# A change to a kernel

A Trainium2 kernel in Tile for eight cores. Each change is traced through the code before it is run; then its result is given, and at the end why.

## The inputs

From the reference program:

~~~python
kernel_name = 'mk_seq_preln_d1_jaxref_r4_01d07f'
~~~

The reference program's inputs, by name, type and shape, before any split over the cores:

~~~text
L0_attn_x: bfloat16 [16, 512, 256]
L0_attn_W_in: bfloat16 [768, 256]
L0_attn_W_out: bfloat16 [256, 384]
L0_attn_A_log: bfloat16 [384, 8]
L0_attn_B: bfloat16 [384, 8]
L0_attn_C: bfloat16 [384, 8]
L0_attn_ln_in_g: bfloat16 [256]
L0_attn_ln_in_b: bfloat16 [256]
L0_attn_ln_out_g: bfloat16 [256]
L0_attn_ln_out_b: bfloat16 [256]
L0_ffn_w1: bfloat16 [8, 1024, 256]
L0_ffn_w2: bfloat16 [8, 256, 512]
L0_ffn_router_w: bfloat16 [8, 256]
~~~

## The kernel

This version passes the check below.

~~~python
from concourse import mybir
import concourse.bass as bass
from concourse.dve_ops import TENSOR_MUL_SAT
from concourse.libnrt import PhysicalAddress
from concourse.replica_groups import get_dma_mask_from_physical, logical_to_physical_core_id
F32 = mybir.dt.float32
BF = mybir.dt.bfloat16
FH = mybir.dt.float16
U16 = mybir.dt.uint16
I32 = mybir.dt.int32
OP = mybir.AluOpType
AF = mybir.ActivationFunctionType
AX = mybir.AxisListType
D = 256
DI = 384
NG = 24
YS = 64.0
EPS = 1e-5
LN001 = -4.605170185988091
LN09 = -0.10536051565782628
TANH5 = 0.9999092042625951
def input_shard_spec():
    return {"L0_attn_x": (("core_a", "core_b", "hbm"), None, None)}
def kernel(tc, ins, outs):
    nc = tc.nc
    v, s, g, t = nc.vector, nc.scalar, nc.gpsimd, nc.tensor
    out = outs[0]
    x_d = ins["L0_attn_x"][:, :, :].flatten_outer_dims()
    with (
        tc.sbuf_pool(name="cst", bufs=1) as cp,
        tc.sbuf_pool(name="wrk", bufs=2) as wp,
        tc.psum_pool(name="ps", bufs=1) as pp,
    ):
        fctx = tc.sbuf_pool(name="front", bufs=1)
        fp = fctx.__enter__()
        keep = ("big", "every", "x2", "xb", "z2", "pos", "pw", "cnt0", "cnt1", "cnt2", "cnt3", "ixs0", "ixs1", "ixs2", "ixs3", "idb", "idh", "fin", "woutT", "gof",
                "rwT", "jr", "jm", "neghalf", "tri", "ones", "sel16", "e256", "rmp")
        def ct(shape, dt, name):
            return (cp if name in keep else fp).tile(shape, dt, name=name, tag=name)
        x = ct([128, 8, D], BF, "x")
        xv = x_d.rearrange("(c j) d -> c j d", j=8)
        nc.sync.dma_start(x[:, 0:4, :], xv[:, 0:4, :])
        nc.sync.dma_start(x[:, 4:8, :], xv[:, 4:8, :])
        winT = ct([128, 2, 768], BF, "winT")
        nc.sync.dma_start_transpose(winT[:], ins["L0_attn_W_in"][:, :])
        woutT = ct([128, 3, D], BF, "woutT")
        nc.sync.dma_start_transpose(woutT[:], ins["L0_attn_W_out"][:, :])
        big = ct([128, 5, 8192], FH, "big")
        w1v = [big[:, q, :].bitcast(BF).rearrange("p (e k f) -> p e k f", e=4, k=2) for q in (0, 2)]
        w2T = big[:, 4, :].bitcast(BF).rearrange("p (e m d) -> p e m d", e=8, m=4)
        for e in range(8):
            nc.sync.dma_start_transpose(w1v[e // 4][:, e % 4, :, :], ins["L0_ffn_w1"][e])
            nc.sync.dma_start_transpose(w2T[:, e, :, :], ins["L0_ffn_w2"][e])
        every = ct([128, 4, 8, 512], BF, "every")
        evf = every[:].rearrange("p q r f -> p (q r f)")
        def yv(q, a, n):
            return big[:, q, a : a + n]
        par = ct([16, 3, NG, 8], BF, "par")
        for i, n in enumerate(("L0_attn_A_log", "L0_attn_B", "L0_attn_C")):
            s.dma_start(par[:, i, :, :], ins[n][:, :].rearrange("(g p) d -> p g d", p=16))
        gb = ct([128, 2, 2], BF, "gb")
        for i, n in enumerate(("L0_attn_ln_in_g", "L0_attn_ln_in_b")):
            s.dma_start(gb[:, i, :], ins[n][:].rearrange("(k p) -> p k", p=128))
        rw = ct([8, D], BF, "rw")
        s.dma_start(rw[:], ins["L0_ffn_router_w"][:, :])
        gob = ct([128, 2, D], BF, "gob")
        for i, n in enumerate(("L0_attn_ln_out_g", "L0_attn_ln_out_b")):
            s.dma_start(gob[:, i, :], ins[n][:].unsqueeze(0).to_broadcast([128, D]))
        ramp = ct([128, 128], F32, "ramp")
        g.iota(ramp[:], [[1, 128]], base=0, channel_multiplier=-1, allow_small_or_imprecise_dtypes=True)
        idh = ct([128, 128], FH, "idh")
        v.tensor_scalar(idh[:], ramp[:], 0.0, None, OP.is_equal)
        idb = ct([128, 128], BF, "idb")
        v.tensor_scalar(idb[:], ramp[:], 0.0, None, OP.is_equal)
        neghalf = ct([128, 8], F32, "neghalf")
        v.memset(neghalf[:], -0.5)
        gbf = ct([128, 2, 2], F32, "gbf")
        v.tensor_copy(gbf[:], gb[:])
        st1 = ct([128, 8, 6], F32, "st1")
        mv1 = ct([128, 8, 2], F32, "mv1")
        vv = ct([128, 8], F32, "vv")
        r1 = ct([128, 8], F32, "r1")
        nm1 = ct([128, 8], F32, "nm1")
        for j in range(8):
            v.bn_stats(st1[:, j, :], x[:, j, :])
            v.bn_aggr(mv1[:, j, :], st1[:, j, :])
            if j % 4 == 3:
                hs = slice(j - 3, j + 1)
                v.tensor_scalar(vv[:, hs], mv1[:, hs, 1], 1.0 + EPS, EPS * EPS, OP.mult, OP.add)
                g.tensor_tensor(r1[:, hs], vv[:, hs], neghalf[:, hs], OP.pow)
                v.scalar_tensor_tensor(nm1[:, hs], mv1[:, hs, 0], -1.0, r1[:, hs], OP.mult, OP.mult)
        xh = yv(3, 6144, 2048).rearrange("p (j d) -> p j d", j=8)
        for j in range(8):
            if j % 2:
                s.activation(xh[:, j, :], x[:, j, :], AF.Identity, scale=r1[:, j : j + 1], bias=nm1[:, j : j + 1])
            else:
                v.tensor_scalar(xh[:, j, :], x[:, j, :], r1[:, j : j + 1], nm1[:, j : j + 1], OP.mult, OP.add)
        xnT = yv(1, 6144, 2048).rearrange("p (k j c) -> p k j c", k=2, j=8)
        for h in range(2):
            for k in range(2):
                pT = pp.tile([128, 4, 128], FH, name="pT", tag="dy"[(h + k) % 2])
                for jj4 in range(4):
                    t.transpose(pT[:, jj4, :], xh[:, 4 * h + jj4, k * 128 : (k + 1) * 128], idh[:])
                o = xnT[:, k, 4 * h : 4 * h + 4, :]
                if h == 0:
                    s.activation(o, pT[:], AF.Identity, scale=gbf[:, 0, k : k + 1], bias=gbf[:, 1, k : k + 1])
                else:
                    v.tensor_scalar(o, pT[:], gbf[:, 0, k : k + 1], gbf[:, 1, k : k + 1], OP.mult, OP.add)
        r3 = ramp[:].rearrange("q (a b) -> q a b", b=16)
        eq = ct([128, 8, 16], F32, "eq")
        v.tensor_scalar(eq[:], r3, 0.0, None, OP.is_equal)
        dlt = ct([128, 16], F32, "dlt")
        v.tensor_reduce(dlt[:], eq[:].rearrange("q a b -> q b a"), AX.X, OP.add)
        jm = ct([128, 8], F32, "jm")
        v.tensor_reduce(jm[:], eq[:], AX.X, OP.add)
        jr = ct([128, 8], F32, "jr")
        g.iota(jr[:], [[1, 8]], base=0, channel_multiplier=0, allow_small_or_imprecise_dtypes=True)
        jj = ct([128, 8], F32, "jj")
        jcol = ct([128, 1], F32, "jcol")
        v.tensor_tensor(jj[:], jm[:], jr[:], OP.mult)
        v.tensor_reduce(jcol[:], jj[:], AX.X, OP.add)
        sg = ct([128, 8], F32, "sg")
        v.memset(sg[:], 1.0)
        v.memset(sg[:, 1::2], -1.0)
        ram2 = ct([128, 15, 16], F32, "ram2")
        g.iota(ram2[:], [[-16, 15], [1, 16]], base=112, channel_multiplier=-1, allow_small_or_imprecise_dtypes=True)
        eqr = ct([128, 15, 16], FH, "eqr")
        v.tensor_scalar(eqr[:], ram2[:], 0.0, None, OP.is_equal)
        sgp = ct([128, 1], F32, "sgp")
        v.tensor_tensor(jj[:], jm[:], sg[:], OP.mult)
        v.tensor_reduce(sgp[:], jj[:], AX.X, OP.add)
        m7 = ct([128, 1], F32, "m7")
        v.tensor_scalar(m7[:], jcol[:], -1.0, 7.0, OP.mult, OP.add)
        jp1 = ct([128, 8], F32, "jp1")
        v.tensor_scalar(jp1[:], jr[:], 1.0, None, OP.add)
        tri = ct([128, 128], BF, "tri")
        v.tensor_scalar(tri[:], ramp[:], 0.0, None, OP.is_gt)
        ones = ct([128, 128], BF, "ones")
        v.memset(ones[:], 1.0)
        sel16 = ct([128, 128], F32, "sel16")
        v.tensor_copy(sel16[:].rearrange("c (a b) -> c a b", b=16), dlt[:].unsqueeze(1).to_broadcast([128, 8, 16]))
        e256 = ct([128, 8], F32, "e256")
        v.tensor_scalar(e256[:], jr[:], 256.0, -1.0, OP.mult, OP.add)
        rmp = ct([128, 256], FH, "rmp")
        g.iota(rmp[:], [[1, 256]], base=0, channel_multiplier=0, allow_small_or_imprecise_dtypes=True)
        sel = ct([16, 128], BF, "sel")
        v.tensor_copy(sel[:].rearrange("p (j q) -> p j q", q=16), idb[0:16, 0:16].unsqueeze(1).to_broadcast([16, 8, 16]))
        pA = pp.tile([128, 512], F32, name="pA", tag="g0")
        pB = pp.tile([128, 512], F32, name="pB", tag="g1")
        pf = par[:].rearrange("p i g d -> p (i g d)")
        t.matmul(pA[:, 0:384], sel[:], pf[:, 0:384], start=True, stop=True)
        t.matmul(pB[:, 0:192], sel[:], pf[:, 384:576], start=True, stop=True)
        lnd = ct([128, NG, 8], F32, "lnd")
        v.tensor_scalar(lnd[:].rearrange("q g d -> q (g d)"), pA[:, 0:192], LN001, 0.0, OP.max, OP.min)
        v.tensor_scalar(lnd[:], lnd[:], LN09, None, OP.add)
        bw = ct([128, NG, 8], F32, "bw")
        wv = ct([128, NG, 8], F32, "wv")
        s.activation(bw[:].rearrange("q g d -> q (g d)"), pA[:, 192:384], AF.Copy, scale=0.1 * YS)
        v.tensor_tensor(wv[:].rearrange("q g d -> q (g d)"), bw[:].rearrange("q g d -> q (g d)"), pB[:, 0:192], OP.mult)
        def dmul(eng, dst, vals, msk):
            return eng.tensor_tensor(
                dst.rearrange("q g (a p) -> q (g a) p", p=16),
                vals[:].rearrange("q g a -> q (g a)").unsqueeze(2).to_broadcast([128, NG * 8, 16]),
                msk[:].unsqueeze(1).to_broadcast([128, NG * 8, 16]),
                OP.mult,
            )
        dltL = ct([128, 16], F32, "dltL")
        v.tensor_scalar(dltL[:], dlt[:], sgp[:], -1.0, OP.mult, OP.mult)
        eL = ct([128, NG, 8], F32, "eL")
        s.activation(eL[:], lnd[:], AF.Exp, scale=m7[:])
        Lm = yv(1, 0, 3072).rearrange("p (g c) -> p g c", g=NG)
        dmul(g, Lm, eL, dltL)
        tmp = ct([128, NG, 8], F32, "tmp")
        lnds = ct([128, NG], F32, "lnds")
        wds = ct([128, NG], F32, "wds")
        jmb = jm[:].unsqueeze(1).to_broadcast([128, NG, 8])
        v.tensor_tensor(tmp[:], lnd[:], jmb, OP.mult)
        v.tensor_reduce(lnds[:], tmp[:], AX.X, OP.add)
        v.tensor_tensor(tmp[:], wv[:], jmb, OP.mult)
        v.tensor_reduce(wds[:], tmp[:], AX.X, OP.add)
        e3 = ct([128, NG, 8], F32, "e3")
        v.tensor_tensor(e3[:], lnds[:].unsqueeze(2).to_broadcast([128, NG, 8]), jp1[:].unsqueeze(1).to_broadcast([128, NG, 8]), OP.mult)
        s.activation(e3[:], e3[:], AF.Exp)
        d8 = ct([128, NG], F32, "d8")
        v.tensor_copy(d8[:], e3[:, :, 7])
        D8 = evf[:, 0:3072].bitcast(FH).rearrange("p (g c) -> p g c", g=NG)
        s.activation(D8, d8[:].unsqueeze(2).to_broadcast([128, NG, 128]), AF.Copy)
        v.memset(D8.rearrange("q g (b c) -> q g b c", b=2)[:, :, :, 0], 0.0)
        v.tensor_tensor(e3[:], e3[:], wds[:].unsqueeze(2).to_broadcast([128, NG, 8]), OP.mult)
        sgn = ct([128, 8], F32, "sgn")
        v.tensor_scalar(sgn[:], sg[:], -1.0, None, OP.mult)
        v.tensor_tensor(e3[:], e3[:], sgn[:].unsqueeze(1).to_broadcast([128, NG, 8]), OP.mult)
        W3 = yv(1, 3072, 3072).rearrange("p (g c) -> p g c", g=NG)
        w3_ins = dmul(g, W3, e3, dlt)
        ek = ct([128, NG, 8], F32, "ek")
        s.activation(ek[:], lnd[:], AF.Exp, scale=jcol[:])
        v.tensor_tensor(ek[:], ek[:], wv[:], OP.mult)
        kv = ct([128, NG], F32, "kv")
        v.tensor_reduce(kv[:], ek[:], AX.X, OP.add)
        kf = ct([128, NG], FH, "kf")
        v.tensor_scalar(kf[:], kv[:], sgp[:], None, OP.mult)
        pk = pp.tile([128, 8, NG], F32, name="pk", tag="u1")
        for a in range(8):
            t.matmul(pk[:, a, :], eqr[:, 7 - a : 15 - a, :].rearrange("q a b -> q (a b)"), kf[:], start=True, stop=True)
        kv2 = ct([128, NG, 8], F32, "kv2")
        v.tensor_copy(kv2[:].rearrange("q g a -> q a g"), pk[:])
        Km = yv(3, 0, 3072).rearrange("p (g c) -> p g c", g=NG)
        dmul(v, Km, kv2, dlt)
        om = ct([128, NG, 8], F32, "om")
        s.activation(om[:], lnd[:], AF.Exp)
        ab = ct([128, NG, 8], F32, "ab")
        s.activation(ab[:], bw[:], AF.Abs)
        aw = ct([128, NG, 8], F32, "aw")
        s.activation(aw[:], wv[:], AF.Abs)
        sc = ct([128, NG], F32, "sc")
        fl = ct([128, NG, 9], BF, "fl")
        bad = ct([1, 1], I32, "bad")
        def check_clips():
            g.tensor_scalar(om[:], om[:], -1.0, 1.0, OP.mult, OP.add)
            v.reciprocal(om[:], om[:])
            g.tensor_tensor(ab[:], ab[:], om[:], OP.mult)
            g.tensor_scalar(fl[:, :, 0:8], ab[:], 10.0 * 0.1 * YS, None, OP.is_gt)
            g.tensor_tensor(aw[:], aw[:], om[:], OP.mult)
            v.tensor_reduce(sc[:], aw[:], AX.X, OP.add)
            g.tensor_scalar(fl[:, :, 8], sc[:], YS, None, OP.is_gt)
            pfl = pp.tile([1, 216], F32, name="pfl", tag="y")
            t.matmul(pfl[:], ones[:, 0:1], fl[:].rearrange("q g d -> q (g d)"), start=True, stop=True)
            cntb = ct([1, 1], F32, "cntb")
            v.tensor_reduce(cntb[:], pfl[:], AX.X, OP.add)
            v.tensor_scalar(bad[:], cntb[:], 1.0, None, OP.min)
        pR = pp.tile([128, 2, 8], BF, name="pR", tag="u0")
        rwT = ct([128, 2, 8], BF, "rwT")
        for k in range(2):
            t.transpose(pR[:, k, :], rw[:, k * 128 : (k + 1) * 128], idb[0:8, 0:8])
        v.tensor_copy(rwT[:], pR[:])
        gof = ct([128, D], F32, "gof")
        v.tensor_copy(gof[:], gob[:, 0, :])
        X = evf[:, 6144:9216].bitcast(FH).rearrange("p (g j c) -> p g j c", g=NG, j=8)
        T = evf[:, 9216:12288].bitcast(FH).rearrange("p (g j c) -> p g j c", g=NG, j=8)
        xT = yv(3, 3072, 3072).rearrange("p (g c) -> p g c", g=NG)
        Z = ct([128, 8, NG, 16], FH, "Z")
        def inproj(blk):
            gs = slice(8 * blk, 8 * blk + 8)
            for off in (0, 384):
                for hj in range(2):
                    ps = pp.tile([128, 4, 128], F32, name="ps", tag="%s%d" % ("gu"[off // 384], hj))
                    for i in range(4):
                        for k in range(2):
                            t.matmul(
                                ps[:, i, :], xnT[:, k, 4 * hj + i, :],
                                winT[:, k, off + 128 * blk : off + 128 * blk + 128], start=(k == 0), stop=(k == 1),
                            )
                    i_ = ps[:].rearrange("c j (g p) -> c g j p", p=16)
                    if off == 0:
                        v.tensor_scalar(X[:, gs, 4 * hj : 4 * hj + 4, :], i_, 5.0, -5.0, OP.min, OP.max)
                    else:
                        s.activation(T[:, gs, 4 * hj : 4 * hj + 4, :], i_, AF.Tanh)
            Tf = T[:, gs].rearrange("c g j p -> c (g j p)")
            v.tensor_scalar(Tf, Tf, TANH5, -TANH5, OP.min, OP.max)
            pT2 = pp.tile([128, 8, 128], FH, name="pT2", tag="d")
            for gg in range(8):
                t.transpose(pT2[:, gg, :], X[:, 8 * blk + gg, :, :].rearrange("c j p -> c (j p)"), idh[:])
            s.activation(xT[:, gs, :], pT2[:], AF.Copy)
        def ssm(q):
            pu = pp.tile([128, 512], F32, name="pu", tag="a%d" % (q % 2))
            for gg in range(4):
                gi = q * 4 + gg
                t.matmul(pu[:, gg * 128 : gg * 128 + 128], Lm[:, gi, :], xT[:, gi, :], start=True, stop=True)
            S = wp.tile([128, 513], FH, name="S", tag="S")
            v.tensor_tensor_scan(
                S[:, 1:513], D8[:, q * 4 : q * 4 + 4, :].rearrange("q g c -> q (g c)"), pu[:], 0.0, OP.mult, OP.add,
            )
            v.memset(S[:, 0:512].rearrange("q (a c) -> q a c", c=64)[:, :, 0], 0.0)
            py = pp.tile([128, 512], F32, name="py", tag=("y", "u1")[q % 2])
            for gg in range(4):
                gi = q * 4 + gg
                t.matmul(py[:, gg * 128 : gg * 128 + 128], xT[:, gi, :], Km[:, gi, :], start=True, stop=False)
                t.matmul(py[:, gg * 128 : gg * 128 + 128], S[:, gg * 128 : gg * 128 + 128], W3[:, gi, :], start=False, stop=True)
            v.tensor_tensor(
                Z[:, :, q * 4 : q * 4 + 4, :].rearrange("c j g p -> c g j p"),
                py[:].rearrange("c (g j p) -> c g j p", g=4, j=8), T[:, q * 4 : q * 4 + 4, :, :], OP.mult,
            )
        def stepwise():
            xs = yv(1, 0, 6144).rearrange("p (j g b c) -> p j g b c", j=8, g=6, b=2)[0:16]
            dec = ct([16, NG, 8], F32, "dec")
            s.activation(dec[:], lnd[0:16], AF.Exp)
            v.tensor_scalar(dec[:], dec[:], -1.0, None, OP.mult)
            b01 = ct([16, NG, 8], F32, "b01")
            v.tensor_scalar(b01[:], par[:, 1], 0.1, None, OP.mult)
            cf = ct([16, NG, 8], F32, "cf")
            v.tensor_copy(cf[:], par[:, 2])
            hst = ct([16, 6, 2, 8], F32, "hst")
            inc = ct([16, 6, 2, 8], F32, "inc")
            yst = ct([16, 6, 2], F32, "yst")
            for gq in range(4):
                gs = slice(6 * gq, 6 * gq + 6)
                for j in range(8):
                    nc.sync.dma_start(out=xs[:, j].rearrange("p g b c -> p g (b c)"), in_=xT[16 * j : 16 * j + 16, gs, :])
                v.memset(hst[:], 0.0)
                def over_b(w):
                    return w[:, gs, :].unsqueeze(2).to_broadcast([16, 6, 2, 8])
                with tc.For_i(0, 64, 1) as i:
                    for j in range(8):
                        xj = xs[:, j, :, :, bass.ds(i, 1)]
                        v.tensor_tensor(inc[:], xj.to_broadcast([16, 6, 2, 8]), over_b(b01), OP.mult)
                        v.tensor_tensor(hst[:], hst[:], over_b(dec), OP.mult)
                        v.tensor_tensor(hst[:], hst[:], inc[:], OP.add)
                        v.tensor_scalar(hst[:], hst[:], 5.0, -5.0, OP.min, OP.max)
                        v.tensor_tensor(inc[:], hst[:], over_b(cf), OP.mult)
                        v.tensor_reduce(yst[:], inc[:], AX.X, OP.add)
                        v.tensor_scalar(yst[:], yst[:], 5.0, -5.0, OP.min, OP.max)
                        v.tensor_scalar(xj, yst[:].unsqueeze(3), YS, None, OP.mult)
                for j in range(8):
                    nc.sync.dma_start(out=xT[16 * j : 16 * j + 16, gs, :], in_=xs[:, j].rearrange("p g b c -> p g (b c)"))
            for q in range(6):
                pyt = pp.tile([128, 4, 128], FH, name="pyt", tag="y")
                for gg in range(4):
                    t.transpose(pyt[:, gg, :], xT[:, 4 * q + gg, :], idh[:])
                v.tensor_tensor(
                    Z[:, :, q * 4 : q * 4 + 4, :].rearrange("c j g p -> c g j p"),
                    pyt[:].rearrange("c g (j p) -> c g j p", p=16), T[:, q * 4 : q * 4 + 4, :, :], OP.mult,
                )
        for blk in range(3):
            inproj(blk)
            ssm(2 * blk)
            ssm(2 * blk + 1)
        with tc.issue_after(w3_ins.ins if hasattr(w3_ins, "ins") else w3_ins):
            check_clips()
        flag = nc.values_load(
            bad[0:1, 0:1], min_val=0, max_val=1, skip_runtime_bounds_check_because="a count clamped to 1",
        )
        with tc.If(flag > 0):
            stepwise()
        xb = ct([128, 8, D], F32, "xb")
        with tc.issue_after(w3_ins.ins if hasattr(w3_ins, "ins") else w3_ins):
            g.tensor_tensor(xb[:], x[:], gob[:, 1, :].unsqueeze(1).to_broadcast([128, 8, D]), OP.add)
            for a, b in ((12288, 16384), (3072, 6144)):
                g.memset(evf[:, a:b], 0.0)
        x2 = xb
        z2 = ct([128, 8, D], FH, "z2")
        pos = ct([128, 8, 8], F32, "pos")
        pw = ct([128, 8, 2], F32, "pw")
        cnt = [ct([1, 16], I32, "cnt%d" % h) for h in range(2)]
        ixs = [ct([128, 33], U16, "ixs%d" % h) for h in range(4)]
        for h in range(4):
            v.memset(ixs[h][:, 32:33], 0)
        def wt(shape, dt, name):
            return wp.tile(shape, dt, name=name, tag=name)
        def bc(ap, shape):
            return ap.to_broadcast(shape)
        def attn_out(h):
            js = [2 * h, 2 * h + 1]
            oc = wt([128, 2, D], F32, "oc")
            po = pp.tile([128, 2, D], F32, name="po", tag="gu"[h % 2] + "0")
            for i, j in enumerate(js):
                pz = pp.tile([128, 3, 128], FH, name="pz", tag="a%d" % (j % 2))
                for k in range(3):
                    t.transpose(pz[:, k, :], Z[:, j, 8 * k : 8 * k + 8, :].rearrange("c g p -> c (g p)"), idh[:])
                zT = wt([128, 3, 128], FH, "zT")
                s.activation(zT[:], pz[:], AF.Copy)
                for k in range(3):
                    t.matmul(po[:, i, :], zT[:, k, :], woutT[:, k, :], start=(k == 0), stop=(k == 2))
            v.tensor_scalar(oc[:], po[:], 5.0 * YS, -5.0 * YS, OP.min, OP.max)
            st = wt([128, 2, 6], F32, "st")
            mv = wt([128, 2, 2], F32, "mv")
            for i in range(2):
                v.bn_stats(st[:, i, :], oc[:, i, :])
                v.bn_aggr(mv[:, i, :], st[:, i, :])
            va = wt([128, 2], F32, "va")
            v.tensor_scalar(va[:], mv[:, :, 1], EPS * YS * YS, None, OP.add)
            ro = wt([128, 2], F32, "ro")
            g.tensor_tensor(ro[:], va[:], neghalf[:, 0:2], OP.pow)
            st2 = wt([128, 2, 6], F32, "st2")
            mv2 = wt([128, 2, 2], F32, "mv2")
            nm = wt([128, 2], F32, "nm")
            v.scalar_tensor_tensor(nm[:], mv[:, :, 0], -1.0, ro[:], OP.mult, OP.mult)
            for i in range(2):
                s.activation(oc[:, i, :], oc[:, i, :], AF.Identity, scale=ro[:, i : i + 1], bias=nm[:, i : i + 1])
            g.tensor_tensor(oc[:], oc[:], gof[:].unsqueeze(1).to_broadcast([128, 2, D]), OP.mult)
            x2h = x2[:, 2 * h : 2 * h + 2, :]
            v.tensor_tensor(x2h, oc[:], x2h, OP.add)
            for i, j in enumerate(js):
                v.bn_stats(st2[:, i, :], x2[:, j, :])
                v.bn_aggr(mv2[:, i, :], st2[:, i, :])
            va2 = wt([128, 2], F32, "va2")
            v.tensor_scalar(va2[:], mv2[:, :, 1], EPS, None, OP.add)
            r2 = wt([128, 2], F32, "r2")
            g.tensor_tensor(r2[:], va2[:], neghalf[:, 0:2], OP.pow)
            nm2 = wt([128, 2], F32, "nm2")
            v.scalar_tensor_tensor(nm2[:], mv2[:, :, 0], -1.0, r2[:], OP.mult, OP.mult)
            pz2 = pp.tile([128, 2, 2, 128], FH, name="pz2", tag="dy"[h % 2])
            for i, j in enumerate(js):
                s.activation(z2[:, j, :], x2[:, j, :], AF.Identity, scale=r2[:, i : i + 1], bias=nm2[:, i : i + 1])
                for k in range(2):
                    t.transpose(pz2[:, i, k, :], z2[:, j, k * 128 : k * 128 + 128], idh[:])
            z2T = wt([128, 2, 2, 128], FH, "z2T")
            s.activation(z2T[:], pz2[:], AF.Copy)
            if h % 2 == 0:
                pl_[0] = pp.tile([128, 144], F32, name="rt", tag="gu"[(h // 2) % 2] + "1")
                pl_[1] = pl_[0][:, 0:32].rearrange("c (j e) -> c j e", e=8)
            for i in range(2):
                for k in range(2):
                    t.matmul(pl_[1][:, 2 * (h % 2) + i, :], z2T[:, i, k, :], rwT[:, k, :], start=(k == 0), stop=(k == 1))
        pl_ = [None, None]
        def router(q):
            lg = wt([128, 4, 8], F32, "lg")
            v.tensor_copy(lg[:], pl_[1])
            mx = wt([128, 4, 8], F32, "mx")
            mi = wt([128, 4, 8], U16, "mi")
            for i in range(4):
                v.max(mx[:, i, :], lg[:, i, :])
                v.max_index(mi[:, i, :], mx[:, i, :], lg[:, i, :])
            mk = wt([128, 2, 4, 8], F32, "mk")
            mif = wt([128, 2, 4], F32, "mif")
            v.tensor_copy(mif[:], mi[:, :, 0:2].rearrange("c j k -> c k j"))
            v.tensor_tensor(
                mk[:].rearrange("c k j e -> c (k j) e"), jr[:].unsqueeze(1).to_broadcast([128, 8, 8]),
                mif[:].rearrange("c k j -> c (k j)").unsqueeze(2).to_broadcast([128, 8, 8]), OP.is_equal,
            )
            msk = wt([128, 4, 8], BF, "msk")
            v.tensor_tensor(msk[:], mk[:, 0], mk[:, 1], OP.add)
            m4 = msk[:].rearrange("c (h i) e -> c h i e", i=2)
            pp1 = pl_[0][:, 32:80]
            rk = pp1[:, 0:32].rearrange("c (h i e) -> c h i e", h=2, i=2)
            for i in range(2):
                t.matmul(pp1[:, 32:48].rearrange("c (h e) -> c h e", h=2), ones[:], m4[:, :, i, :], start=(i == 0), stop=(i == 1))
            t.matmul(rk[:, :, 0, :], tri[:], m4[:, :, 0, :], start=True, stop=True)
            t.matmul(rk[:, :, 1, :], ones[:], m4[:, :, 0, :], start=True, stop=False)
            t.matmul(rk[:, :, 1, :], tri[:], m4[:, :, 1, :], start=False, stop=True)
            v.tensor_scalar(cnt[q][:], pp1[0:1, 32:48], 1.0, None, OP.max)
            pr = wt([128, 4, 8], F32, "pr")
            p4 = pos[:, 4 * q : 4 * q + 4, :]
            ph = p4.rearrange("c j e -> c (j e)")
            v.scalar_tensor_tensor(pr[:].rearrange("c j e -> c (j e)"), pp1[:, 0:32], 1.0, msk[:].rearrange("c j e -> c (j e)"), OP.add, OP.mult)
            v.tensor_scalar(ph, pr[:].rearrange("c j e -> c (j e)"), -1.0, None, OP.add)
            v.tensor_tensor(pr[:], pr[:], e256[:].unsqueeze(1).to_broadcast([128, 4, 8]), OP.add)
            ix = wt([128, 2, 4], F32, "ix")
            v.tensor_tensor(mk[:], mk[:], pr[:].unsqueeze(1).to_broadcast([128, 2, 4, 8]), OP.mult)
            v.tensor_reduce(ix[:].rearrange("c k j -> c (k j)"), mk[:].rearrange("c k j e -> c (k j) e"), AX.X, OP.add)
            ixm = wt([128, 8, 8], F32, "ixm")
            v.tensor_tensor(
                ixm[:], ix[:].rearrange("c k j -> c (k j)").unsqueeze(2).to_broadcast([128, 8, 8]),
                jm[:].unsqueeze(1).to_broadcast([128, 8, 8]), OP.mult,
            )
            pi = pl_[0][:, 80:144].rearrange("c (k h m) -> c k h m", k=2, h=2)
            t.matmul(pl_[0][:, 80:144], sel16[:], ixm[:].rearrange("c a m -> c (a m)"), start=True, stop=True)
            for hh in range(2):
                v.tensor_copy(ixs[2 * q + hh][:, 0:32].rearrange("c (k m) -> c k m", k=2), pi[:, :, hh, :])
            dl = wt([128, 4, 8], F32, "dl")
            v.tensor_tensor(dl[:], mx[:], bc(mx[:, :, 0:1], [128, 4, 8]), OP.subtract)
            th = wt([128, 4, 8], F32, "th")
            s.activation(th[:], dl[:], AF.Tanh, scale=0.5)
            den = wt([128, 4, 8], F32, "den")
            v.tensor_scalar(den[:], th[:], -1.0, 1.0, OP.mult, OP.add)
            v.reciprocal(den[:], den[:])
            ex = wt([128, 4, 8], F32, "ex")
            v.tensor_scalar(ex[:], th[:], 1.0, None, OP.add)
            v.tensor_tensor(ex[:], ex[:], den[:], OP.mult)
            sm = wt([128, 4], F32, "sm")
            v.tensor_reduce(sm[:], ex[:], AX.X, OP.add)
            v.reciprocal(sm[:], sm[:])
            v.tensor_tensor(pw[:, 4 * q : 4 * q + 4, :], ex[:, :, 0:2], sm[:].unsqueeze(2).to_broadcast([128, 4, 2]), OP.mult)
        fin = cp.tile([128, 8, D], BF, name="fin")
        ET = mybir.EngineType
        why = "counts of 256 tokens, at least 1"
        sh = {}
        engs = ((t, ET.PE), (v, ET.DVE), (s, ET.Activation))
        nv = {}
        def counts(h):
            for eng, et in engs:
                _, nv[et, h] = nc.values_load_multi_w_load_instructions(
                    cnt[h // 2][0:1, 8 * (h % 2) : 8 * (h % 2) + 8], engines=[et], min_val=1, max_val=256,
                    skip_runtime_bounds_check_because=why,
                )
        def shapes(h, e):
            for eng, et in engs:
                one = (1, nv[et, h][e])
                if eng is t:
                    shp = [[one]]
                elif eng is v:
                    shp = [[one], [one, (256, 2)], [one, (264, 2)]]
                else:
                    shp = [[one, (256, 2)], [one, (264, 2)], [(2, nv[et, h][e]), (1, 2)]]
                sh[et, h, e] = [eng.shape_register(3 * e + q) for q in range(len(shp))]
                eng.move_shape(sh[et, h, e], shp)
        def Yq(h):
            return big[:, 1 + 2 * (h % 2), 0:4096]
        ohs, zds, a1s = {}, {}, {}
        def onehot(h, e):
            if e == 0:
                counts(h)
            shapes(h, e)
            oh = wp.tile([128, 2, 256], BF, name="oh", tag="oh%d" % (e % 2))
            r = sh[ET.DVE, h, e][0]
            for i in range(2):
                v.tensor_scalar(
                    oh[:, i, :].shape_from_register(r), rmp[:].shape_from_register(r),
                    pos[:, 2 * h + i, e : e + 1], None, OP.is_equal,
                )
            ohs[h, e] = oh
        def disp(h, e):
            pd = pp.tile([128, 2, 256], F32, name="pd", tag="d")
            r = sh[ET.PE, h, e][0]
            oh = ohs[h, e]
            for k in range(2):
                for i in range(2):
                    t.matmul(
                        pd[:, k, :].shape_from_register(r), z2[:, 2 * h + i, k * 128 : k * 128 + 128],
                        oh[:, i, :].shape_from_register(r), start=(i == 0), stop=(i == 1),
                    )
            zd = wp.tile([128, 2, 256], BF, name="zd", tag="zd")
            r = sh[ET.Activation, h, e][0]
            s.activation(zd[:].shape_from_register(r), pd[:].shape_from_register(r), AF.Copy)
            zds[h, e] = zd
        def w1(h, e):
            zd = zds[h, e]
            r = sh[ET.PE, h, e][0]
            ra = sh[ET.Activation, h, e]
            rd = sh[ET.DVE, h, e]
            for mm in range(2):
                pg = pp.tile([128, 2, 256], F32, name="pg", tag="g%d" % mm)
                pu = pp.tile([128, 2, 256], F32, name="pu", tag="u%d" % mm)
                for p_, off in ((pg, 0), (pu, 512)):
                    for m2 in range(2):
                        o = off + (2 * mm + m2) * 128
                        for k in range(2):
                            t.matmul(
                                p_[:, m2, :].shape_from_register(r), w1v[e // 4][:, e % 4, k, o : o + 128],
                                zd[:, k, :].shape_from_register(r), start=(k == 0), stop=(k == 1),
                            )
                si = wp.tile([128, 2, 264], FH, name="si", tag="si")
                s.activation(si[:, :, 0:256].shape_from_register(ra[1]), pg[:].shape_from_register(ra[0]), AF.Silu)
                a1 = wp.tile([128, 2, 256], BF, name="a1", tag="a1%d" % mm)
                v.custom_op(
                    TENSOR_MUL_SAT, out=a1[:].shape_from_register(rd[1]), in0=pu[:].shape_from_register(rd[1]),
                    in1=si[:, :, 0:256].shape_from_register(rd[2]), s0=3.0e38, s1=-3.0e38,
                )
                a1s[h, e, mm] = a1
        def w2(h, e):
            py = pp.tile([128, 2, 256], F32, name="py", tag="y")
            r = sh[ET.PE, h, e][0]
            for hh in range(2):
                for m in range(4):
                    t.matmul(
                        py[:, hh, :].shape_from_register(r), w2T[:, e, m, hh * 128 : hh * 128 + 128],
                        a1s[h, e, m // 2][:, m % 2, :].shape_from_register(r), start=(m == 0), stop=(m == 3),
                    )
            r = sh[ET.Activation, h, e]
            Y = Yq(h).rearrange("p (e n q) -> p e q n", e=8, q=2)
            s.activation(Y[:, e].shape_from_register(r[2]), py[:].shape_from_register(r[0]), AF.Copy)
        Gs = {}
        def gather(h):
            Gs[h] = wt([128, 516], F32, "G")
            g.indirect_copy(Gs[h][:], Yq(h).bitcast(F32), ixs[h][:], i_know_this_is_slow=True)
        def combine(h):
            Gh = Gs[h][:].bitcast(FH).rearrange("p (n q) -> p n q", q=2)
            for i in range(2):
                j = 2 * h + i
                pc = pp.tile([128, 2, 2, 128], F32, name="pc", tag="a%d" % i)
                for k in range(2):
                    for hh in range(2):
                        o = k * 256 + i * 128
                        t.matmul(pc[:, k, hh, :], Gh[:, o : o + 128, hh], idh[:], start=True, stop=True)
                f1 = wt([128, D], F32, "f1")
                v.scalar_tensor_tensor(f1[:], pc[:, 0].rearrange("c a b -> c (a b)"), pw[:, j, 0:1], x2[:, j, :], OP.mult, OP.add)
                v.scalar_tensor_tensor(fin[:, j, :], pc[:, 1].rearrange("c a b -> c (a b)"), pw[:, j, 1:2], f1[:], OP.mult, OP.add)
        def moe():
            seq = [(h, e) for h in range(4) for e in range(8)]
            onehot(*seq[0])
            disp(*seq[0])
            onehot(*seq[1])
            for i, (h, e) in enumerate(seq):
                if i + 1 < 32:
                    disp(*seq[i + 1])
                if i + 2 < 32:
                    onehot(*seq[i + 2])
                w1(h, e)
                if i:
                    w2(*seq[i - 1])
                if h and e == 0:
                    gather(h - 1)
                if h and e == 5:
                    combine(h - 1)
                    send(h - 1)
            w2(3, 7)
            gather(3)
            combine(3)
            send(3)
        def send(h):
            mine = fin[:, 2 * h : 2 * h + 2, :].rearrange("c j d -> c (j d)")
            if h == 0:
                cc.wait_entry_barrier(synchronizes=[fin[:]])
            for arm in tc.SwitchCoreId([ET.Pool], n=128):
                rank = arm.logical % 8
                root = arm.logical - rank
                me, dst = [logical_to_physical_core_id(q) for q in (arm.logical, root)]
                pa = PhysicalAddress.from_phys(dst)
                if rank:
                    cc.remote_dma(
                        every[:, h, rank, :], mine, remote_sem=cc.sems[h], pid=pa.pnc, routing_id=pa.rid,
                        dma_engine_mask=get_dma_mask_from_physical(me, dst),
                    )
                else:
                    n = sum(get_dma_mask_from_physical(logical_to_physical_core_id(root + q), dst).bit_count() for q in range(1, 8))
                    cc.wait_inc(cc.sems[h], n, acquire=[every[:, h, 1:8, :]])
            ov = out[:, :, :].flatten_outer_dims().rearrange("(r c j) d -> c r j d", r=8, j=8)[:, :, 2 * h : 2 * h + 2, :]
            nc.sync.dma_start(out=ov[:, 0], in_=mine.rearrange("c (j d) -> c j d", j=2))
            nc.sync.dma_start(out=ov[:, 1:8], in_=every[:, h, 1:8, :].rearrange("c r (j d) -> c r j d", j=2))
        with tc.collective(replica_groups=[list(range(8))], shared_outs=[every[:]], sems=4) as cc:
            for q in range(2):
                attn_out(2 * q)
                attn_out(2 * q + 1)
                router(q)
            with tc.manual_schedule(engines={ET.PE, ET.Activation, ET.DVE}):
                moe()
        fctx.__exit__(None, None, None)
~~~

## The check

Each version is built for the chip and then run in the instruction-level simulator with its race detector on. The run must end, and the outputs must be finite and agree with the reference within bounds. A version can fail by a data race, a semaphore race, a deadlock, NaN or inf, wrong values, a read of memory that it has not written, or a refusal by the build. The simulator fills memory that was never written with NaN and refuses most reads of bytes that still belong to an earlier tile. Tile gives a tile its slot at its first write; tiles of one tag take their slots in the order in which the code first writes them, while other ready work may be reordered; a deadlock over slots is found when the kernel is built.

## Change 1, to the kernel above

~~~diff
--- before.py
+++ after.py
@@ -29,6 +29,7 @@
     with (
         tc.sbuf_pool(name="cst", bufs=1) as cp,
         tc.sbuf_pool(name="wrk", bufs=2) as wp,
+        tc.sbuf_pool(name="wr1", bufs=1) as w1p,
         tc.psum_pool(name="ps", bufs=1) as pp,
     ):
         fctx = tc.sbuf_pool(name="front", bufs=1)
@@ -208,6 +209,8 @@
         dmul(v, Km, kv2, dlt)
         om = ct([128, NG, 8], F32, "om")
         s.activation(om[:], lnd[:], AF.Exp)
+        warm = ct([128, 1], F32, "warm")
+        s.activation(warm[:], om[:, 0, 0:1], AF.Silu)
         ab = ct([128, NG, 8], F32, "ab")
         s.activation(ab[:], bw[:], AF.Abs)
         aw = ct([128, NG, 8], F32, "aw")
@@ -348,10 +351,13 @@
             return wp.tile(shape, dt, name=name, tag=name)
         def bc(ap, shape):
             return ap.to_broadcast(shape)
-        def attn_out(h):
+        def w4(shape, dt, name, h):
+            return w1p.tile(shape, dt, name=name, tag="%s%d" % (name, h))
+        live = {}
+        def attn_a(h):
             js = [2 * h, 2 * h + 1]
-            oc = wt([128, 2, D], F32, "oc")
-            po = pp.tile([128, 2, D], F32, name="po", tag="gu"[h % 2] + "0")
+            oc = w4([128, 2, D], F32, "oc", h)
+            po = pp.tile([128, 2, D], F32, name="po", tag="gu"[h % 2] + "01"[h // 2])
             for i, j in enumerate(js):
                 pz = pp.tile([128, 3, 128], FH, name="pz", tag="a%d" % (j % 2))
                 for k in range(3):
@@ -361,18 +367,22 @@
                 for k in range(3):
                     t.matmul(po[:, i, :], zT[:, k, :], woutT[:, k, :], start=(k == 0), stop=(k == 2))
             v.tensor_scalar(oc[:], po[:], 5.0 * YS, -5.0 * YS, OP.min, OP.max)
-            st = wt([128, 2, 6], F32, "st")
-            mv = wt([128, 2, 2], F32, "mv")
+            st = w4([128, 2, 6], F32, "st", h)
+            mv = w4([128, 2, 2], F32, "mv", h)
             for i in range(2):
                 v.bn_stats(st[:, i, :], oc[:, i, :])
                 v.bn_aggr(mv[:, i, :], st[:, i, :])
-            va = wt([128, 2], F32, "va")
+            live[h] = oc, mv
+        def attn_b(h):
+            js = [2 * h, 2 * h + 1]
+            oc, mv = live[h]
+            va = w4([128, 2], F32, "va", h)
             v.tensor_scalar(va[:], mv[:, :, 1], EPS * YS * YS, None, OP.add)
-            ro = wt([128, 2], F32, "ro")
+            ro = w4([128, 2], F32, "ro", h)
             g.tensor_tensor(ro[:], va[:], neghalf[:, 0:2], OP.pow)
-            st2 = wt([128, 2, 6], F32, "st2")
-            mv2 = wt([128, 2, 2], F32, "mv2")
-            nm = wt([128, 2], F32, "nm")
+            st2 = w4([128, 2, 6], F32, "st2", h)
+            mv2 = w4([128, 2, 2], F32, "mv2", h)
+            nm = w4([128, 2], F32, "nm", h)
             v.scalar_tensor_tensor(nm[:], mv[:, :, 0], -1.0, ro[:], OP.mult, OP.mult)
             for i in range(2):
                 s.activation(oc[:, i, :], oc[:, i, :], AF.Identity, scale=ro[:, i : i + 1], bias=nm[:, i : i + 1])
@@ -382,21 +392,25 @@
             for i, j in enumerate(js):
                 v.bn_stats(st2[:, i, :], x2[:, j, :])
                 v.bn_aggr(mv2[:, i, :], st2[:, i, :])
-            va2 = wt([128, 2], F32, "va2")
+            live[h] = mv2
+        def attn_c(h):
+            js = [2 * h, 2 * h + 1]
+            mv2 = live[h]
+            va2 = w4([128, 2], F32, "va2", h)
             v.tensor_scalar(va2[:], mv2[:, :, 1], EPS, None, OP.add)
-            r2 = wt([128, 2], F32, "r2")
+            r2 = w4([128, 2], F32, "r2", h)
             g.tensor_tensor(r2[:], va2[:], neghalf[:, 0:2], OP.pow)
-            nm2 = wt([128, 2], F32, "nm2")
+            nm2 = w4([128, 2], F32, "nm2", h)
             v.scalar_tensor_tensor(nm2[:], mv2[:, :, 0], -1.0, r2[:], OP.mult, OP.mult)
             pz2 = pp.tile([128, 2, 2, 128], FH, name="pz2", tag="dy"[h % 2])
             for i, j in enumerate(js):
                 s.activation(z2[:, j, :], x2[:, j, :], AF.Identity, scale=r2[:, i : i + 1], bias=nm2[:, i : i + 1])
                 for k in range(2):
                     t.transpose(pz2[:, i, k, :], z2[:, j, k * 128 : k * 128 + 128], idh[:])
-            z2T = wt([128, 2, 2, 128], FH, "z2T")
+            z2T = w4([128, 2, 2, 128], FH, "z2T", h)
             s.activation(z2T[:], pz2[:], AF.Copy)
             if h % 2 == 0:
-                pl_[0] = pp.tile([128, 144], F32, name="rt", tag="gu"[(h // 2) % 2] + "1")
+                pl_[0] = pp.tile([128, 144], F32, name="rt", tag="a%d" % (h // 2))
                 pl_[1] = pl_[0][:, 0:32].rearrange("c (j e) -> c j e", e=8)
             for i in range(2):
                 for k in range(2):
@@ -607,10 +621,20 @@
             nc.sync.dma_start(out=ov[:, 0], in_=mine.rearrange("c (j d) -> c j d", j=2))
             nc.sync.dma_start(out=ov[:, 1:8], in_=every[:, h, 1:8, :].rearrange("c r (j d) -> c r j d", j=2))
         with tc.collective(replica_groups=[list(range(8))], shared_outs=[every[:]], sems=4) as cc:
-            for q in range(2):
-                attn_out(2 * q)
-                attn_out(2 * q + 1)
-                router(q)
+            attn_a(0)
+            attn_a(1)
+            attn_b(0)
+            attn_b(1)
+            attn_a(2)
+            attn_a(3)
+            attn_c(0)
+            attn_c(1)
+            router(0)
+            attn_b(2)
+            attn_b(3)
+            attn_c(2)
+            attn_c(3)
+            router(1)
             with tc.manual_schedule(engines={ET.PE, ET.Activation, ET.DVE}):
                 moe()
         fctx.__exit__(None, None, None)
~~~

### Trace

1. Hunks, in order.
 - Pools: `w1p`, SBUF, `bufs=1`, opened between `wrk` and the PSUM pool.
 - `warm`: [128,1] F32 in `front`, written by a Silu activation from `om[:, 0, 0:1]`.
 - `attn_out` becomes `attn_a`: `oc`, `st`, `mv` move to `w1p` with tags `oc0`..`oc3` and so on; `po` takes tag g0, u0, g1, u1 for h = 0..3.
 - `attn_b`: `va`, `ro`, `st2`, `mv2`, `nm` in `w1p`; handover through `live[h]`.
 - `attn_c`: `va2`, `r2`, `nm2`, `z2T` in `w1p`; `rt` moves from g1/u1 to a0 (h=0) and a1 (h=2).
 - Call order: a0 a1 b0 b1 a2 a3 c0 c1 router0 b2 b3 c2 c3 router1, then `moe()`.

2. SBUF space. `front` is left only at `fctx.__exit__` at the end, so all four pools are live together. Tile bytes per partition are rounded up to 32.
 - `cst`: big 81920, every 32768, xb 8192, z2 4096, fin 4096, woutT 1536, gof 1024, sel16 and rmp 1024, idb/idh/tri/ones 1024, ixs 384, pos 256, cnt 128, pw 64, and rwT/jr/jm/neghalf/e256 160. Sum 136672.
 - `front`: Z 6144, x 4096, winT 3072, par 1152, gob 1024, ram2 960, ramp/eq/rw 1536, eqr 480, fl 448, fifteen of 768 (lnd, bw, wv, eL, tmp, e3, ek, kv2, om, ab, aw, dec, b01, cf: fourteen on recount, 10752), hst and inc 768, sel 256, st1 192, mv1 64. The six of 96 (lnds, wds, d8, kv, sc: five, 480) and the rest, dlt/dltL/kf/yst 256 and fourteen of 32 (448), bring it to 32128; with `warm`, 32160.
 - `wrk`: S 1056, zT 768, router tiles 1632, oh 2048, zd 1024, si 1056, a1 2048, G 2080, f1 1024, in all 12736; two buffers give 25472.
 - `w1p`: oc 2048, z2T 1024, st and st2 128, eight small ones 256, in all 3456; four heads give 13824.
 Total 208128. The Trainium skill's SBUF page gives 224 KiB active less 16 KiB of descriptor scratch, about 208 KiB. The margin is about 4,700 bytes. It fits, though narrowly; even 64-byte rounding of the roughly 65 smallest tiles would add only about 2 KiB.

3. `warm`. Does it read unwritten bytes? The line before, `s.activation(om[:], lnd[:], AF.Exp)`, writes all of `om` on 128 partitions, and `lnd` is clamped to at most 0 before LN009-scale `LN09` is added, so `om` lies in (0, 1) and Silu of it is finite. `check_clips` rewrites `om` later from `g`; that write-after-read is on a tracked tile. Nothing reads `warm`, and operands and output are matching [128,1] SBUF views. Silu is already used in `w1`, so no new table set joins the kernel.

4. Correction to the wording of step 3: the constant is `LN09`, about -0.105, and the conclusion is unchanged.

5. `live`. Does any stage take the wrong entry? `attn_a(h)` stores `(oc, mv)`, `attn_b(h)` unpacks it and stores `mv2`, and `attn_c(h)` takes that. For h=0 the calls come a, b, c; for h=2, a2 precedes b2 precedes c2. No h is overwritten by another. `oc` is read-modified in `attn_b` and added into `x2h`; with one tag per h no second tile can claim its bytes, nor those of `mv` while a2 and a3 run.

6. PSUM tags. There are eight: d, y, g0, g1, u0, u1, a0, a1, one bank each. First-write order from here on:
 - a0: pz(j=0), pz(2), pz(4), pz(6), rt for heads 0-1, then `pc` of `combine`.
 - a1: pz(1), pz(3), pz(5), pz(7), rt for heads 2-3, then `pc`.
 - g0: po(0), then `pg`; u0: po(1), then `pu`; g1: po(2); u1: po(3); each after the last `ps`, `pk` or `py` there.
 - d: pz2(0), pz2(2), `pd`; y: pz2(1), pz2(3), then `py` of `w2`.

 Could a cycle arise, with rt in a0 waiting for pz(6) while pz(6) needs something behind rt? pz(6) reads only `Z` and `idh`, and its release needs the copy to `zT`. `zT` has two slots, freed by the `po` matmuls. po(3) in u1 needs the earlier `py` drained into `Z`. None of these reads z2, lg or any router result, so a0 drains first and the chain has no return edge.

7. The second `rt`. `attn_c(2)` rebinds `pl_[0]` and `pl_[1]`; does `router(0)` still use the old tile? `router(0)` is called before `attn_c(2)`, so its instructions were traced with the a0 tile. `attn_c(3)`, with h odd, and `router(1)` use a1. Every `router` tile in `wrk` has two slots for two calls.

8. Accumulation bits. `rt` is 144 fp32, 576 bytes, inside one bank. Each logit group is `start=(k == 0), stop=(k == 1)`, both of its matmuls need only one `z2T` copy and `rwT`, and they are issued one after the other. The skill's PSUM page says a first matmul clears bits over the whole bank and not data; finished logits therefore survive later starts. In `router` the counts pair and the `rk` pair likewise both wait on `msk` alone. The a0 bank held transposes before, but the first logit matmul has `start`, so old bits do not enter the sum. `po`'s three matmuls for i=0 share one `zT`, and the same holds for i=1.

9. Bank conflicts. Can PE write a bank that ScalarE or VectorE still reads? pz(6) must be read out by `s.activation(zT[:], pz[:], AF.Copy)` before rt takes the slot, and a slot passes on only after all accessors of the earlier tile. Across rt to `pc`: `combine(0)` writes a0 and a1 after the `ixs` copies from both rt tiles, again by release. Distinct live tiles have distinct banks.

10. Pool and vector neighbours. `g.tensor_tensor(ro...)` reads `va`, written on VectorE, and `neghalf`; the cross-engine waits come from tile accesses. `x2h` adds touch columns 2h..2h+1 only, after the `xb` fill on `g`. `attn_c` reads `x2[:, j, :]` after that add, as a tracked dependency.

11. Into `moe()`. `onehot(0,0)` reads `pos` and `cnt[0]`, and h=2 reads `cnt[1]`; both routers stand before the manual block, so `pos`, `pw`, `ixs`, `z2` all have their writers first. Collective sends and `cc.sems` are not altered.

12. Weighing. No unordered access, slot cycle or stale name was found. The riskiest new access is rt in a0 behind four `pz` tiles; it closes at `s.activation(zT[:], pz[:], AF.Copy)`, which frees the bank without needing any later stage. The next risk is SBUF space, which fits by about 4,700 bytes on this sum. The forecast is that the version will pass.

Verdict before the run: it passes the check (chance of passing: 86 in 100).

### Result

The version passed the check.

## Why change 1 passed

A near version deadlocked:

~~~text
concourse.bass_interp.DeadlockException: Deadlock detected!
Tile pz_1232 (needed by I-1233, InstMatmult from kernel.py::363) is waiting for a slot of tag 'a1' of pool 'ps' (bufs=1); all of that tag's slots are held by pz_1120.
Tile pz_1111 (needed by I-1112, InstMatmult from kernel.py::363) is waiting for a slot of tag 'a0' of pool 'ps' (bufs=1); all of that tag's slots are held by rt_1104.
If the tiles on a line above must be live at the same time, raise bufs= for their tag or give some of them another tag.
Core 0, ins I-1113, InstMatmult from kernel.py::363 deadlocked waiting for instruction I-1112, InstMatmult from kernel.py::363 to start in instruction I-1113
[cut]
~~~

From that version to this one:

~~~diff
--- before.py
+++ after.py
@@ -354,5 +354,6 @@
         def w4(shape, dt, name, h):
             return w1p.tile(shape, dt, name=name, tag="%s%d" % (name, h))
-        def attn_out(h):
+        live = {}
+        def attn_a(h):
             js = [2 * h, 2 * h + 1]
             oc = w4([128, 2, D], F32, "oc", h)
@@ -372,4 +373,8 @@
                 v.bn_stats(st[:, i, :], oc[:, i, :])
                 v.bn_aggr(mv[:, i, :], st[:, i, :])
+            live[h] = oc, mv
+        def attn_b(h):
+            js = [2 * h, 2 * h + 1]
+            oc, mv = live[h]
             va = w4([128, 2], F32, "va", h)
             v.tensor_scalar(va[:], mv[:, :, 1], EPS * YS * YS, None, OP.add)
@@ -388,4 +393,8 @@
                 v.bn_stats(st2[:, i, :], x2[:, j, :])
                 v.bn_aggr(mv2[:, i, :], st2[:, i, :])
+            live[h] = mv2
+        def attn_c(h):
+            js = [2 * h, 2 * h + 1]
+            mv2 = live[h]
             va2 = w4([128, 2], F32, "va2", h)
             v.tensor_scalar(va2[:], mv2[:, :, 1], EPS, None, OP.add)
@@ -613,8 +622,18 @@
             nc.sync.dma_start(out=ov[:, 1:8], in_=every[:, h, 1:8, :].rearrange("c r (j d) -> c r j d", j=2))
         with tc.collective(replica_groups=[list(range(8))], shared_outs=[every[:]], sems=4) as cc:
-            for q in range(2):
-                attn_out(2 * q)
-                attn_out(2 * q + 1)
-                router(q)
+            attn_a(0)
+            attn_a(1)
+            attn_b(0)
+            attn_b(1)
+            attn_a(2)
+            attn_a(3)
+            attn_c(0)
+            attn_c(1)
+            router(0)
+            attn_b(2)
+            attn_b(3)
+            attn_c(2)
+            attn_c(3)
+            router(1)
             with tc.manual_schedule(engines={ET.PE, ET.Activation, ET.DVE}):
                 moe()
~~~

The most exposed place is tag `a0`, one bank with `bufs=1`. It now holds the `pz` tiles of even j and also the first `rt`, under `tag="a%d" % (h // 2)`. What keeps it sound is the call order: `attn_a(1)` stands before `attn_c(0)`, and `attn_a(3)` before `attn_c(2)`. Here all four `attn_a` calls precede `attn_c(0)`. First writes in `a0` therefore run pz for j = 0, 2, 4, 6, and then `rt`. Each `pz` is freed by `s.activation(zT[:], pz[:], AF.Copy)`, which needs nothing from `rt`. In `a1` the j = 1, 3, 5, 7 tiles likewise all precede the second `rt`.

The near version called whole `attn_out` stages. There `rt` was written in head 0, before the j = 2 `pz` of head 1. `rt` is released only after `router(0)`, whose logits include head 1's, and those come through that same `pz`. The message says this: pz_1111 waits for `a0`, "held by rt_1104". The `a1` line, pz_1232 behind pz_1120, is likely a consequence; I-1113 waits for I-1112.

The rule comes from the statement on slots in the check above (first writes of one tag follow code order) and from the message. This deadlock gives no program, so nothing reaches a chip.

The trace in hindsight. The forecast was right. Step 6 decided it: it listed the `a0` order as four `pz` tiles, then `rt`, and found no return edge. It did not name the call order as the cause of that list, nor try `rt` ahead of a `pz`, which is the case that deadlocked.

Step 2 corrects its two miscounts (fifteen, six) in place, and step 4 corrects the constant's name in step 3. The space sum recounts: 136672 + 32160 + 25472 + 13824 = 208128, leaving about 4,700 of about 212,800.

Step 8's claim that paired matmuls "are issued one after the other" rested on a guess about the scheduler. The pass settles the doubts over space and slot order, and, for the simulator only, those over these accumulation groups.

To carry over. When a long-lived PSUM tile is moved to a `bufs=1` tag that shorter tiles share, list the tag's first writes in call order, and check that no tile queued behind the long-lived one feeds the work that must finish before it is released.
